# A change to a kernel

A Trainium2 kernel in raw Bass. Each change is traced through the code before it is run; then its result is given, and at the end why.

## The inputs

From the reference program:

~~~python
kernel_name = 'mk_macaron_d1_jaxref_r8_6c8691'
~~~

The reference program's inputs, by name, type and shape:

~~~text
L0_attn_x: float32 [2, 1024, 128]
L0_attn_Wq: float32 [128, 128]
L0_attn_Wk: float32 [128, 128]
L0_attn_Wv: float32 [128, 128]
L0_attn_Wo: float32 [128, 128]
L0_ffn_Wqkv: float32 [6, 128, 3072]
L0_ffn_q_scale: float32 [6, 64]
L0_ffn_k_scale: float32 [6, 64]
L0_ffn_Wo: float32 [6, 1024, 128]
L0_ffn_ln_g: float32 [6, 128]
L0_ffn_ln_b: float32 [6, 128]
L0_ffn_W1: float32 [6, 128, 682]
L0_ffn_b1: float32 [6, 682]
L0_ffn_W2: float32 [6, 341, 128]
L0_ffn_b2: float32 [6, 128]
~~~

## The kernel

This version passes the check below. Parts that the changes do not touch are left out, as marked.

~~~python
from contextlib import ExitStack
import numpy as np
import concourse.bass as bass
from concourse import mybir
FP32 = mybir.dt.float32
BF16 = mybir.dt.bfloat16
INT32 = mybir.dt.int32
ALU = mybir.AluOpType
ACT = mybir.ActivationFunctionType
AX_X = mybir.AxisListType.X
P = 128
BATCH, SEQ, DIM = 2, 1024, 128
DEPTH, HEADS, DHEAD = 6, 16, 64
WINDOW = 32
INNER = HEADS * DHEAD
FF = int(DIM * 4 * 2 / 3)
FFB = [P, P, FF - 2 * P]
TILES = BATCH * SEQ // P
PAIRS = TILES // 2
TPB = SEQ // P
PADDED = WINDOW + SEQ
KEYS = 64 + WINDOW
QUAD = 4 * KEYS
BODIES = DEPTH * PAIRS
# ... lines 25 to 33 stand in the diff
SKIPPED = len(TURN) - len(FIRST_TURN)
def job(n, name):
    if isinstance(n, int) and n == 0:
        return FIRST_TURN.index(name)
    if isinstance(n, int) and n == BODIES:
        return len(TURN) * BODIES - SKIPPED + REST.index(name)
    return n * len(TURN) + (TURN.index(name) - SKIPPED)
def bank_of(n, name):
    if isinstance(n, int):
        return 5 + job(n, name) % 3
    return 5 + (TURN.index(name) - SKIPPED) % 3
# ... lines 45 to 52 stand in the diff
def known(eng, value):
    return value if isinstance(value, int) else eng.snap(value)
def pair_column(n):
    p = n % PAIRS
    return p * (2 * P) + p // (PAIRS // 2) * WINDOW + WINDOW
def over_turns(eng, body):
    body(0)
# ... lines 60 to 66 left out
class Rsqrt:
    def __init__(self, eng, done, count, x, xc, y, a, b):
        self.eng, self.done, self.count = eng, done, count
        self.x, self.xc, self.y, self.a, self.b = x, xc, y, a, b
        self.k = 0
    def step(self):
        e, k = self.eng, self.k
        if k:
            e.wait_ge(self.done, self.count + k)
        if k == 0:
            i = e.tensor_scalar(self.xc, self.x, 1e-24, None, ALU.max)
        elif k == 1:
            i = e.tensor_scalar(self.y.bitcast(INT32), self.xc.bitcast(INT32), -0.5, RSQRT_MAGIC, ALU.mult, ALU.add)
        elif k % 3 == 2:
            i = e.scalar_tensor_tensor(self.a, self.y, -0.5, self.y, ALU.mult, ALU.mult)
        elif k % 3 == 0:
            i = e.tensor_tensor(self.b, self.a, self.xc, ALU.mult)
        else:
            i = e.scalar_tensor_tensor(self.y, self.b, 1.5, self.y, ALU.add, ALU.mult)
        i.then_inc(self.done, 1)
        self.k += 1
    def rest(self):
        while self.k < STEPS:
            self.step()
def layernorm_to_columns(nc, base, xT, ident, psum, name):
    with ExitStack() as ctx:
        sb = lambda n, s: ctx.enter_context(nc.sbuf_tensor(f"{name}_{n}", s, FP32))
        sem = lambda n: ctx.enter_context(nc.semaphore(f"{name}_{n}"))
        centred, square = sb("centred", [P, TILES, DIM]), sb("square", [P, TILES, DIM])
        mean, var, varc = sb("mean", [P, TILES]), sb("var", [P, TILES]), sb("varc", [P, TILES])
        rstd, ta, tb = sb("rstd", [P, TILES]), sb("ta", [P, TILES]), sb("tb", [P, TILES])
        stats, newton, normed, turned, evacuated = (sem(x) for x in ("stats", "newton", "normed", "turned", "evacuated"))
# ... lines 99 to 132 left out
        sem = lambda n: ctx.enter_context(nc.semaphore(f"{name}_{n}"))
# ... lines 134 to 148 left out
def stack(nc, dram, const, xT, psum, name):
    ident, ident16, masks, tables = const["ident"], const["ident16"], const["masks"], const["tables"]
    inside = const["inside"]
    ctx = ExitStack()
    with ctx:
        def sb(n, shape, dt=FP32):
            return ctx.enter_context(nc.sbuf_tensor(f"{name}_{n}", shape, dt))
        def sem(n):
            return ctx.enter_context(nc.semaphore(f"{name}_{n}"))
        w_qkv = sb("w_qkv", [P, 3 * INNER])
# ... lines 159 to 166 left out
        squares = sb("squares", [P, 4, 512])
        norm2 = sb("norm2", [P, 2 * HEADS])
        norm2c = sb("norm2c", [P, 2 * HEADS])
        rnorm = sb("rnorm", [P, 2 * HEADS])
        na, nb = sb("na", [P, 2 * HEADS]), sb("nb", [P, 2 * HEADS])
# ... lines 172 to 174 left out
        qT = sb("qT", [P, 8, P])
        kT = sb("kT", [P, 2, 8, 2, WINDOW + P])
        v_tok = sb("v_tok", [P, 2, INNER])
# ... lines 178 to 195 left out
        hidden = sb("hidden", [P, 3, 2 * P])
        y2 = sb("y2", [P, 2 * P])
        proj_full, s_full, tr_full = sem("proj_full"), sem("s_full"), sem("tr_full")
        tr_evac, v_evac, squared, exp_done = sem("tr_evac"), sem("v_evac"), sem("squared"), sem("exp_done")
        zeroed = sem("zeroed")
        xs_done, max_done, s_sub, sum_done, rec_done = (sem(x) for x in ("xs_done", "max_done", "s_sub", "sum_done", "rec_done"))
        rotary_done, norm2_done, newton = sem("rotary_done"), sem("norm2_done"), sem("newton")
# ... lines 203 to 220 stand in the diff
            def load_wo(l):
                if not (isinstance(l, int) and l == 0):
                    wait(sp, tr_full, known(sp, job(PAIRS * l, "A*WO") + 1))
                sp.dma_start(w_o[:], dram["Wo"][bass.ds(l, 1), :, :].rearrange("o (j p) n -> p (o j) n", p=P)).then_inc(wo_loaded, 16)
            def load_ffn(l):
                wait(sp, x2_done, known(sp, PAIRS * l))
                sp.dma_start(w_1[:], dram["W1"][bass.ds(l, 1), :, :].rearrange("o p n -> p (o n)")).then_inc(ffn_loaded, 16)
                sp.dma_start(w_2[:, 0:2, :], dram["W2"][bass.ds(l, 1), 0:2 * P, :].rearrange("o (j p) n -> p (o j) n", p=P)).then_inc(ffn_loaded, 16)
                sp.dma_start(w_2[0:FFB[2], 2, :], dram["W2"][bass.ds(l, 1), 2 * P:FF, :].rearrange("o p n -> p (o n)")).then_inc(ffn_loaded, 16)
                sp.dma_start(ffn_cols[:], dram["ffn_cols"][bass.ds(l, 1), :, :].rearrange("o p n -> p (o n)")).then_inc(ffn_loaded, 16)
            def move_v(n, s):
                wait(sp, v_evac, 2 * (2 * n + s) + 2)
                now, before = v_tok[:, s, :], v_tok[:, 1 - s, :]
# ... lines 234 to 236 left out
            def layer(l, first, last):
# ... lines 238 to 240 left out
                    load_wo(l)
                move_v(n, 1)
                if not first:
                    load_ffn(l)
                with sp.Fori(1, PAIRS - 1) as p:
                    move_v(n + p, 0)
                    move_v(n + p, 1)
# ... lines 248 to 262 stand in the diff
            layer(0, True, False)
            with sp.Fori(1, DEPTH - 1) as l:
                layer(l, False, False)
            layer(DEPTH - 1, False, True)
        @block.tensor
        def _(pe):
# ... lines 269 to 326 stand in the diff
                    for b in range(2):
                        for h2 in range(2):
                            h = 8 * half + 2 * pr + h2
                            last = nc.tensor.matmul(
                                bank[64 * h2:64 * h2 + 64, pr * P + 64 * b:pr * P + 64 * b + 64],
                                v_win[:, 1 - s, b, h * DHEAD:(h + 1) * DHEAD],
                                pT[:, h // 4, h % 4 * P + 64 * b:h % 4 * P + 64 * b + 64],
                                start=True, stop=True, skip_group_check=True)
                last.then_inc(tr_full, 1)
            def times_wo(n):
                bank = tenant(n, "A*WO")
                pe.wait_ge(tr_evac, job(n, "A*OT1") + 1)
                pe.wait_ge(wo_loaded, (n - 1) // PAIRS * 16 + 16)
                for j in range(8):
# ... lines 341 to 347 stand in the diff
                last.then_inc(tr_full, 1)
            def ffn_columns(n):
                bank = tenant(n, "B*XN")
                pe.wait_ge(xn_done, n)
                for t in range(2):
                    last = nc.tensor.transpose(bank[:, t * P:(t + 1) * P], xn_tok[:, t, :], ident[:])
                last.then_inc(tr_full, 1)
            def ffn_up(n, j):
                bank = tenant(n, f"B*H{j}")
# ... lines 357 to 363 left out
            def ffn_down(n):
                bank = tenant(n, "B*FO")
                pe.wait_ge(hidden_done, 3 * n)
                for j, m in enumerate(FFB):
                    last = nc.tensor.matmul(bank[:, 0:2 * P], w_2[0:m, j, :], hidden[0:m, j, :], start=(j == 0), stop=(j == 2))
                last.then_inc(tr_full, 1)
            def turn(n):
                first = isinstance(n, int) and n == 0
                for s in range(2):
# ... lines 373 to 417 stand in the diff
            ffn_tokens(BODIES)
            ffn_columns(BODIES)
            for j in range(3):
                ffn_up(BODIES, j)
            ffn_down(BODIES)
        @block.scalar
        def _(act):
            def evac(n, name):
# ... lines 426 to 457 stand in the diff
                nc.scalar.activation(oT[:, 4 * half:4 * half + 4, (1 - s) * P:(2 - s) * P], bank.rearrange("p (j t) -> p j t", j=4),
                                     ACT.Copy).then_inc(tr_evac, 1)
            def evac_wo(n):
                bank = evac(n, "A*WO")
# ... lines 462 to 468 stand in the diff
                act.wait_ge(ffn_loaded, (n - 1) // PAIRS * 64 + 64)
                nc.scalar.activation(xnT[:], bank[:, 0:2 * P], ACT.Identity, bias=ffn_cols[:, 1:2], scale=ffn_cols[:, 0:1]).then_inc(tr_evac, 1)
            def evac_up(n, j):
                m = FFB[j]
                bank = evac(n, f"B*H{j}")
                wait(act, hidden_done, 3 * (n - 1))
                nc.scalar.activation(gate[0:m, j, :], bank[0:m, 2 * P:4 * P], ACT.Gelu, bias=ffn_cols[0:m, 5 + j:6 + j])
                nc.scalar.activation(up[0:m, j, :], bank[0:m, 0:2 * P], ACT.Identity, bias=ffn_cols[0:m, 2 + j:3 + j]).then_inc(tr_evac, 1)
            def evac_down(n):
                bank = evac(n, "B*FO")
                wait(act, x2_done, n - 1)
                nc.scalar.activation(y2[:], bank[:, 0:2 * P], ACT.Identity, bias=ffn_cols[:, 8:9]).then_inc(tr_evac, 1)
            def turn(n):
                first = isinstance(n, int) and n == 0
                for s in range(2):
# ... lines 484 to 527 stand in the diff
            evac_ffn_tokens(BODIES)
            evac_ffn_columns(BODIES)
            for j in range(3):
                evac_up(BODIES, j)
            evac_down(BODIES)
        @block.vector
        def _(dve):
            def shift(n, s):
# ... lines 536 to 546 stand in the diff
                                  ALU.subtract).then_inc(s_sub, 1)
            def sum_of(i, q):
                dve.wait_ge(exp_done, 4 * i + q + 1)
                dve.tensor_reduce(total[:, 4 * q:4 * q + 4], heads4(probs[:, q, :]), AX_X, ALU.add).then_inc(sum_done, 1)
            def invert_sum(i, q):
# ... lines 552 to 559 stand in the diff
                if c == 0:
                    dve.wait_ge(tables_done, i + 1)
                wait(dve, qk_normed, 4 * (i - 1) + c + 1)
                straight_c = straight[:, c, :].rearrange("p (h d) -> p h d", d=DHEAD)
# ... lines 564 to 584 stand in the diff
                dve.tensor_tensor(x1T[:, bass.ds(c, 2 * P)], y1[:], xT[:, bass.ds(c, 2 * P)], ALU.add).then_inc(x1_done, 1)
                dve.wait_ge(x1_done, n)
                dve.tensor_scalar(xs2[0:64, :], x1T[0:64, bass.ds(c, 2 * P)], 1.0, None, ALU.mult)
                dve.tensor_scalar(xs2[64:P, :], x1T[64:P, bass.ds(c - 1, 2 * P)], 1.0, None, ALU.mult).then_inc(xs2_done, 1)
# ... lines 589 to 595 stand in the diff
                if step == 1:
                    x = dve.tensor_scalar(lmean[:], lmean[:], -1.0 / DIM, None, ALU.mult)
                if step == 2:
                    x = dve.tensor_tensor(xc_tok[:], x_tok[:], spread(lmean[:], full), ALU.add)
                if step == 3:
                    x = dve.tensor_tensor(lsq[:], xc_tok[:], xc_tok[:], ALU.mult)
# ... lines 602 to 609 left out
            def layernorm_apply(n):
                dve.wait_ge(ln_newton, STEPS * n)
                dve.tensor_tensor(xn_tok[:], xc_tok[:], spread(rstd[:], [P, 2, P]), ALU.mult).then_inc(xn_done, 1)
            def gated(n, j):
                m = FFB[j]
                dve.wait_ge(tr_evac, job(n, f"B*H{j}") + 1)
                dve.tensor_tensor(hidden[0:m, j, :], up[0:m, j, :], gate[0:m, j, :], ALU.mult).then_inc(hidden_done, 1)
            def ffn_residual(n):
                c = pair_column(n - 1)
                dve.wait_ge(tr_evac, job(n, "B*FO") + 1)
                dve.tensor_tensor(xT[:, bass.ds(c, 2 * P)], y2[:], x1T[:, bass.ds(c, 2 * P)], ALU.add).then_inc(x2_done, 1)
            def turn(n):
                first = isinstance(n, int) and n == 0
                last = isinstance(n, int) and n == BODIES - 1
                for s in range(2):
# ... lines 625 to 696 stand in the diff
            dve.memset(x1T[:], 0.0).then_inc(zeroed, 1)
# ... lines 698 to 707 stand in the diff
            layernorm_rsqrt(BODIES).rest()
            layernorm_apply(BODIES)
            for j in range(3):
                gated(BODIES, j)
            ffn_residual(BODIES)
        @block.gpsimd
        def _(pool):
            def fold(i, n, s):
                pool.wait_ge(scales_loaded, i // TILES * 16 + 16)
                wait(pool, norm2_done, 4 * (i - 1))
                at = (n % (TPB // 2) * 2 + s) * (4 * DHEAD)
                pool.tensor_tensor(turn_tables[:, s, :], tables[:, bass.ds(at, 4 * DHEAD)], qk_scales[:], ALU.mult).then_inc(tables_done, 1)
            def normalise(i, q):
                pool.wait_ge(rec_done, 4 * i + q + 1)
                pool.tensor_tensor(heads4(probs_n[:, q, :]), heads4(probs[:, q, :]),
                                   spread(rtotal[:, 4 * q:4 * q + 4], [P, 4, KEYS]), ALU.mult).then_inc(probs_normed, 1)
            def add(i, c):
# ... lines 725 to 733 stand in the diff
            def turn(n):
                first = isinstance(n, int) and n == 0
                last = isinstance(n, int) and n == BODIES - 1
                for s in range(2):
                    i = 2 * n + s
# ... lines 739 to 758 stand in the diff
    ident, ident16, masks = const["ident"], const["ident16"], const["masks"]
    HD = DIM // HEADS
    BLOCKS = 2 * TILES
    ctx = ExitStack()
    with ctx:
        def sb(n, shape, dt=FP32):
            return ctx.enter_context(nc.sbuf_tensor(f"wa_{n}", shape, dt))
        def sem(n):
            return ctx.enter_context(nc.semaphore(f"wa_{n}"))
# ... lines 768 to 783 left out
        loaded, kv_full, kv_evac, q_spread = sem("loaded"), sem("kv_full"), sem("kv_evac"), sem("q_spread")
        s_full, max_done, s_sub, exp_done = sem("s_full"), sem("max_done"), sem("s_sub"), sem("exp_done")
        sum_done, rec_done, probs_normed = sem("sum_done"), sem("rec_done"), sem("probs_normed")
# ... lines 787 to 794 left out
        def _(sp):
# ... lines 796 to 798 left out
        def _(pe):
# ... lines 800 to 814 left out
            def scores(t, s, q):
                wait(pe, s_sub, 4 * t + q - 1)
                pe.wait_ge(q_spread, t + 1)
                mask = masks[:, bass.ds(t // 2 % (TPB // 2) * QUAD, QUAD)] if s == 0 else masks[:, QUAD:2 * QUAD]
                nc.tensor.matmul(s_bank(q), ident16[:], mask, start=True, stop=False, skip_group_check=True)
                for h in range(4):
                    for b in range(2):
                        last = nc.tensor.matmul(s_bank(q)[64 * b:64 * b + 64, h * KEYS:(h + 1) * KEYS],
                                                q_heads[:, s, 4 * q + h, 64 * b:64 * b + 64],
                                                k_tile[:, s, 64 * b:64 * b + KEYS], start=False, stop=True, skip_group_check=True)
                last.then_inc(s_full, 1)
            def turn_probs(t, q):
                wait(pe, p_evac, 4 * t + q - 1)
                pe.wait_ge(probs_normed, 4 * t + q + 1)
                for h in range(4):
                    last = nc.tensor.transpose(psum[0:KEYS, 2 + q % 2, h * P:(h + 1) * P], probs_n[:, q, h * KEYS:(h + 1) * KEYS], ident[:])
                last.then_inc(p_turned, 1)
# ... lines 832 to 871 left out
            def exps(t, q):
                act.wait_ge(s_sub, 4 * t + q + 1)
                wait(act, probs_normed, 4 * (t - 1) + q + 1)
                nc.scalar.activation(probs[:, q, :], shifted[:, q, :], ACT.Exp).then_inc(exp_done, 1)
            def evac_p(t, q):
                act.wait_ge(p_turned, 4 * t + q + 1)
                nc.scalar.activation(pT[:, q, :], psum[0:KEYS, 2 + q % 2, :], ACT.Copy).then_inc(p_evac, 1)
# ... lines 879 to 935 left out
            def normalise(t, q):
                pool.wait_ge(rec_done, 4 * t + q + 1)
                wait(pool, p_turned, 4 * (t - 1) + q + 1)
                pool.tensor_tensor(heads4(probs_n[:, q, :]), heads4(probs[:, q, :]),
                                   spread(rtotal[:, 4 * q:4 * q + 4], [P, 4, KEYS]), ALU.mult).then_inc(probs_normed, 1)
# ... lines 941 to 954 left out
def macaron(nc, dram, out):
    ctx = ExitStack()
    with ctx:
        def sb(n, shape, dt=FP32):
            return ctx.enter_context(nc.sbuf_tensor(n, shape, dt))
# ... lines 960 to 963 left out
            "masks": sb("masks", [P, TPB // 2 * QUAD], BF16), "tables": sb("tables", [P, TPB * 4 * DHEAD]),
            "inside": sb("inside", [P, TPB // 2]),
        }
        psum = ctx.enter_context(nc.psum_tensor("psum", [P, 8, 512], FP32))
# ... lines 968 to 998 left out
    half = np.arange(0, DHEAD, 2, dtype=f)
# ... lines 1000 to 1005 left out
    scale = (base_scale[None, :].astype(f) ** power[:, None].astype(f)).astype(f)
    scale = np.concatenate([scale, scale], -1)
# ... lines 1008 to 1032 left out
    for part in range(2):
# ... lines 1034 to 1043 left out
        "inside": np.tile(np.arange(TPB // 2) > 0, (P, 1)).astype(np.float32),
# ... lines 1045 to 1047 left out
    dram = {n: nc.dram_tensor(f"in_{n}", v.shape, mybir.dt.from_np(v.dtype), kind="ExternalInput").ap() for n, v in arrays.items()}
# ... lines 1049 to 1052 left out
~~~

## The check

Each version is built for the chip and then run in the instruction-level simulator with its race detector on. The run must end, and the outputs must be finite and agree with the reference within bounds. A version can fail by a data race, a semaphore race, a deadlock, NaN or inf, wrong values, a read of memory that it has not written, or a refusal by the build. The simulator fills memory that was never written with NaN and refuses most reads of bytes that still belong to an earlier tile.

## Change 1, to the kernel above

~~~diff
--- before.py
+++ after.py
@@ -25,9 +25,10 @@
 MASKED = -1.0e30
 RSQRT_MAGIC = float(0x5F3759DF)
 STEPS = 11
-CHUNKS = ["q0", "k0", "q1", "k1", "v0", "v1"]
-TURN_A = ["*PT2", "*OT0", "*PT3", "*OT1", "*WO", "QT0", "KT0", "QT1", "KT1", "*XT", "PT0", "PT1"]
-TURN_B = ["PT2", "OT0", "PT3", "*XN", "OT1", "*H0", "*H1", "*H2", "QT0", "KT0", "QT1", "KT1", "*FO", "PT0", "PT1"]
+CHUNKS = ["q0", "k0", "v0", "q1", "k1", "v1"]
+TURN_A = ["*QT1", "*KT1", "*PT0", "*PT1", "*OT0", "QT0", "KT0", "*PT2", "*PT3", "*OT1", "*WO"]
+TURN_B = ["QT1", "KT1", "*XT", "PT0", "PT1", "OT0", "QT0", "KT0", "*XN", "PT2", "PT3", "*H0", "*H1", "*H2",
+          "OT1", "*FO"]
 TURN = ["A" + x for x in TURN_A] + ["B" + x for x in TURN_B]
 FIRST_TURN = [x for x in TURN if "*" not in x]
 REST = [x for x in TURN if "*" in x]
@@ -45,8 +46,6 @@
 assert len(TURN) % 3 == 0
 def of_tile_before(s, name):
     return "B" + name if s else "A*" + name
-def end_of_part_before(n, s, name):
-    return job(n, "A" + name) if s else (n - 1) * len(TURN) + (TURN.index("B" + name) - SKIPPED)
 def wait(eng, sem, value):
     if not (isinstance(value, int) and value <= 0):
         eng.wait_ge(sem, value)
@@ -203,18 +202,18 @@
         kprev_done, x1_done, xs2_done, ln_done, xn_done = (sem(x) for x in ("kprev_done", "x1_done", "xs2_done", "ln_done", "xn_done"))
         hidden_done, x2_done, ln_newton = sem("hidden_done"), sem("x2_done"), sem("ln_newton")
         tables_done, probs_normed, qk_added, qk_normed = (sem(x) for x in ("tables_done", "probs_normed", "qk_added", "qk_normed"))
-        loaded = {x: sem(x + "_loaded") for x in "qkv"}
+        loaded = [sem("first_heads_loaded"), sem("last_heads_loaded")]
         scales_loaded, wo_loaded, ffn_loaded, v_moved = (sem(x) for x in ("scales_loaded", "wo_loaded", "ffn_loaded", "v_moved"))
         block = ctx.enter_context(nc.Block())
         def s_bank(q):
             return psum[:, 3 + q % 2, 0:QUAD]
         @block.sync
         def _(sp):
-            def load_columns(l, part):
-                at = slice(part * INNER, (part + 1) * INNER)
+            def load_half(l, half):
                 if not (isinstance(l, int) and l == 0):
-                    sp.wait_ge(proj_full, known(sp, 6 * TILES * l - 6 + (3, 4, 6)[part]))
-                sp.dma_start(w_qkv[:, at], dram["Wqkv"][bass.ds(l, 1), :, at].rearrange("o p n -> p (o n)")).then_inc(loaded["qkv"[part]], 16)
+                    sp.wait_ge(proj_full, known(sp, 6 * TILES * l - 3 + 3 * half))
+                view = lambda ap: ap.rearrange("p (t h n) -> p t h n", t=3, h=2)[:, :, half, :]
+                sp.dma_start(view(w_qkv[:]), view(dram["Wqkv"][bass.ds(l, 1), :, :].rearrange("o p n -> (o p) n"))).then_inc(loaded[half], 16)
             def load_scales(l):
                 wait(sp, tables_done, known(sp, TILES * l))
                 sp.dma_start(qk_scales[:], dram["qk_scales"][bass.ds(l, 1), :, :].rearrange("o p n -> p (o n)")).then_inc(scales_loaded, 16)
@@ -248,15 +247,12 @@
                 move_v(n + PAIRS - 1, 0)
                 if not last:
                     load_scales(l + 1)
-                    load_columns(l + 1, 0)
-                    load_columns(l + 1, 1)
+                    load_half(l + 1, 0)
+                    load_half(l + 1, 1)
                 move_v(n + PAIRS - 1, 1)
-                if not last:
-                    load_columns(l + 1, 2)
-            load_columns(0, 0)
-            load_columns(0, 1)
+            load_half(0, 0)
             load_scales(0)
-            load_columns(0, 2)
+            load_half(0, 1)
             load_wo(0)
             load_ffn(0)
             sp.wait_ge(zeroed, 2)
@@ -269,58 +265,53 @@
             def project(i, par, c):
                 if c == 0:
                     pe.wait_ge(xs_done, i + 1)
-                at = {"v": 2 * INNER, "q": 0, "k": INNER}[CHUNKS[c][0]] + 512 * int(CHUNKS[c][1])
-                if c == 0:
-                    wait(pe, norm2_done, 4 * i)
-                elif c < 3:
-                    wait(pe, v_evac, 2 * (i - 1) + c)
+                what, half = CHUNKS[c][0], int(CHUNKS[c][1])
+                at = {"q": 0, "k": INNER, "v": 2 * INNER}[what] + 512 * half
+                if what == "v":
+                    wait(pe, v_evac, 2 * i + half)
                 else:
-                    wait(pe, norm2_done, 4 * i + c - 2)
-                if CHUNKS[c][1] == "0":
-                    pe.wait_ge(loaded[CHUNKS[c][0]], i // TILES * 16 + 16)
+                    wait(pe, norm2_done, 4 * i + 2 * half + c % 3 - 1)
+                if what == "q":
+                    pe.wait_ge(loaded[half], i // TILES * 16 + 16)
                 nc.tensor.matmul(psum[:, c % 3, :], xs[:, par, :], w_qkv[:, at:at + 512],
                                  start=True, stop=True).then_inc(proj_full, 1)
             def scores(n, s, q):
-                i = 2 * n + s
+                i, par = (2 * n + s, s) if q < 2 else (2 * n + s - 1, 1 - s)
                 wait(pe, s_sub, 4 * i + q - 1)
                 if q == 0:
                     pe.wait_ge(tr_evac, job(n, "AB"[s] + "KT0") + 1)
                     wait(pe, kprev_done, i)
                 if q == 2:
-                    pe.wait_ge(tr_evac, job(n, "AB"[s] + "KT1") + 1)
-                mask = masks[:, bass.ds(n % (TPB // 2) * QUAD, QUAD)] if s == 0 else masks[:, QUAD:2 * QUAD]
+                    pe.wait_ge(tr_evac, job(n, of_tile_before(s, "KT1")) + 1)
+                mask = masks[:, bass.ds(n % (TPB // 2) * QUAD, QUAD)] if par == 0 else masks[:, QUAD:2 * QUAD]
                 nc.tensor.matmul(s_bank(q), ident16[:], mask, start=True, stop=False, skip_group_check=True)
                 for pr in range(2):
                     for b in range(2):
                         last = nc.tensor.matmul(
                             s_bank(q)[64 * b:64 * b + 64, pr * 2 * KEYS:(pr + 1) * 2 * KEYS],
-                            qT[:, 2 * q + pr, 64 * b:64 * b + 64], kT[:, s, 2 * q + pr, :, 64 * b:64 * b + KEYS],
+                            qT[:, 2 * q + pr, 64 * b:64 * b + 64], kT[:, par, 2 * q + pr, :, 64 * b:64 * b + KEYS],
                             start=False, stop=True, skip_group_check=True)
                 last.then_inc(s_full, 1)
             def tenant(n, name):
                 wait(pe, tr_evac, job(n, name) - 2)
                 return psum[:, bank_of(n, name), :]
             def turn_qk(n, s, what, half):
-                name = "AB"[s] + what + str(half)
+                name, i = ("AB"[s] + what + "0", 2 * n + s) if half == 0 else (of_tile_before(s, what + "1"), 2 * n + s - 1)
                 bank = tenant(n, name)
-                c = CHUNKS.index(what[0].lower() + str(half))
-                pe.wait_ge(qk_normed, 4 * (2 * n + s) + c + 1)
+                c = 2 * half + "QK".index(what[0])
+                pe.wait_ge(qk_normed, 4 * i + c + 1)
                 for j in range(4):
                     last = nc.tensor.transpose(bank[:, j * P:(j + 1) * P], qk[:, c, j * P:(j + 1) * P], ident[:])
                 last.then_inc(tr_full, 1)
             def turn_probs(n, s, q):
-                name, i = ("AB"[s] + f"PT{q}", 2 * n + s) if q < 2 else (of_tile_before(s, f"PT{q}"), 2 * n + s - 1)
-                bank = tenant(n, name)
-                pe.wait_ge(probs_normed, 4 * i + q + 1)
+                bank = tenant(n, of_tile_before(s, f"PT{q}"))
+                pe.wait_ge(probs_normed, 4 * (2 * n + s - 1) + q + 1)
                 for h in range(4):
                     last = nc.tensor.transpose(bank[0:KEYS, h * P:(h + 1) * P], probs_n[:, q, h * KEYS:(h + 1) * KEYS], ident[:])
                 last.then_inc(tr_full, 1)
             def times_v(n, s, half):
                 bank = tenant(n, of_tile_before(s, f"OT{half}"))
-                if half == 0:
-                    pe.wait_ge(tr_evac, end_of_part_before(n, s, "PT1") + 1)
-                else:
-                    pe.wait_ge(tr_evac, job(n, of_tile_before(s, "PT3")) + 1)
+                pe.wait_ge(tr_evac, job(n, of_tile_before(s, f"PT{2 * half + 1}")) + 1)
                 if half == 0:
                     pe.wait_ge(v_moved, 48 * (2 * n + s))
                 for pr in range(4):
@@ -341,7 +332,7 @@
                     last = nc.tensor.matmul(bank[:, 0:2 * P], w_o[:, j, :], oT[:, j, :], start=(j == 0), stop=(j == 7))
                 last.then_inc(tr_full, 1)
             def ffn_tokens(n):
-                bank = tenant(n, "A*XT")
+                bank = tenant(n, "B*XT")
                 pe.wait_ge(xs2_done, n)
                 for t in range(2):
                     last = nc.tensor.transpose(bank[:, t * P:(t + 1) * P], xs2[:, t * P:(t + 1) * P], ident[:])
@@ -373,45 +364,50 @@
                     i = 2 * n + s
                     before = not (first and s == 0)
                     ffn = not first and s == 1
-                    wo = not first and s == 0
                     project(i, s, 0)
                     project(i, s, 1)
                     if before:
+                        turn_qk(n, s, "QT", 1)
+                        turn_qk(n, s, "KT", 1)
+                    project(i, s, 2)
+                    if ffn:
+                        ffn_tokens(n)
+                    if before:
+                        turn_probs(n, s, 0)
+                        turn_probs(n, s, 1)
+                        scores(n, s, 2)
+                        times_v(n, s, 0)
+                        scores(n, s, 3)
+                    project(i, s, 3)
+                    project(i, s, 4)
+                    turn_qk(n, s, "QT", 0)
+                    turn_qk(n, s, "KT", 0)
+                    if ffn:
+                        ffn_columns(n)
+                    project(i, s, 5)
+                    if before:
                         turn_probs(n, s, 2)
-                    project(i, s, 2)
-                    if before:
-                        times_v(n, s, 0)
-                    project(i, s, 3)
-                    if before:
                         turn_probs(n, s, 3)
-                    project(i, s, 4)
-                    if ffn:
-                        ffn_columns(n)
-                    if before:
-                        times_v(n, s, 1)
-                    project(i, s, 5)
-                    if wo:
-                        times_wo(n)
                     if ffn:
                         for j in range(3):
                             ffn_up(n, j)
-                    turn_qk(n, s, "QT", 0)
-                    turn_qk(n, s, "KT", 0)
-                    turn_qk(n, s, "QT", 1)
                     scores(n, s, 0)
-                    turn_qk(n, s, "KT", 1)
+                    if before:
+                        times_v(n, s, 1)
                     scores(n, s, 1)
-                    if wo:
-                        ffn_tokens(n)
+                    if s == 0 and not first:
+                        times_wo(n)
                     if ffn:
                         ffn_down(n)
-                    scores(n, s, 2)
-                    turn_probs(n, s, 0)
-                    scores(n, s, 3)
-                    turn_probs(n, s, 1)
             over_turns(pe, turn)
+            turn_qk(BODIES, 0, "QT", 1)
+            turn_qk(BODIES, 0, "KT", 1)
+            turn_probs(BODIES, 0, 0)
+            turn_probs(BODIES, 0, 1)
+            scores(BODIES, 0, 2)
+            times_v(BODIES, 0, 0)
+            scores(BODIES, 0, 3)
             turn_probs(BODIES, 0, 2)
-            times_v(BODIES, 0, 0)
             turn_probs(BODIES, 0, 3)
             times_v(BODIES, 0, 1)
             times_wo(BODIES)
@@ -426,32 +422,32 @@
                 act.wait_ge(tr_full, job(n, name) + 1)
                 return psum[:, bank_of(n, name), :]
             def evac_q(n, s, half):
-                bank = evac(n, "AB"[s] + f"QT{half}")
-                wait(act, s_full, 4 * (2 * n + s))
+                bank = evac(n, "AB"[s] + "QT0" if half == 0 else of_tile_before(s, "QT1"))
+                wait(act, s_full, 4 * (2 * n + s - 1 - half) + 2 * half + 2)
                 nc.scalar.activation(qT[:, 4 * half:4 * half + 4, :], bank.rearrange("p (j t) -> p j t", j=4),
                                      ACT.Copy).then_inc(tr_evac, 1)
             def evac_k(n, s, half):
-                bank = evac(n, "AB"[s] + f"KT{half}").rearrange("p (j t) -> p j t", j=4)
+                bank, par = (evac(n, "AB"[s] + "KT0"), s) if half == 0 else (evac(n, of_tile_before(s, "KT1")), 1 - s)
+                bank = bank.rearrange("p (j t) -> p j t", j=4)
                 act.wait_ge(zeroed, 2)
                 for h2 in range(2):
                     r = slice(64 * h2, 64 * h2 + 64)
-                    last = nc.scalar.activation(kT[r, s, 4 * half:4 * half + 4, h2, WINDOW:], bank[r], ACT.Copy)
+                    last = nc.scalar.activation(kT[r, par, 4 * half:4 * half + 4, h2, WINDOW:], bank[r], ACT.Copy)
                 last.then_inc(tr_evac, 1)
-            def evac_v(i, par, c):
-                act.wait_ge(proj_full, 6 * i + 5 + c)
+            def evac_v(i, par, half):
+                act.wait_ge(proj_full, 6 * i + 3 * half + 3)
                 wait(act, v_moved, 48 * i)
-                nc.scalar.activation(v_tok[:, par, 512 * c:512 * c + 512], psum[:, 1 + c, :], ACT.Copy).then_inc(v_evac, 1)
+                nc.scalar.activation(v_tok[:, par, 512 * half:512 * half + 512], psum[:, 2, :], ACT.Copy).then_inc(v_evac, 1)
             def square(i, c):
-                act.wait_ge(proj_full, 6 * i + c + 1)
+                act.wait_ge(proj_full, 6 * i + c + c // 2 + 1)
                 wait(act, norm2_done, 4 * (i - 1) + c + 1)
-                nc.scalar.activation(squares[:, c, :], psum[:, c % 3, :], ACT.Square).then_inc(squared, 1)
-            def exps(n, s, q):
-                i = 2 * n + s
+                nc.scalar.activation(squares[:, c, :], psum[:, c % 2, :], ACT.Square).then_inc(squared, 1)
+            def exps(i, q):
                 act.wait_ge(s_sub, 4 * i + q + 1)
                 wait(act, probs_normed, 4 * (i - 1) + q + 1)
                 nc.scalar.activation(probs[:, q, :], shifted[:, q, :], ACT.Exp, scale=8.0).then_inc(exp_done, 1)
             def evac_p(n, s, q):
-                bank = evac(n, "AB"[s] + f"PT{q}" if q < 2 else of_tile_before(s, f"PT{q}"))
+                bank = evac(n, of_tile_before(s, f"PT{q}"))
                 nc.scalar.activation(pT[:, q, :], bank[0:KEYS, :], ACT.Copy).then_inc(tr_evac, 1)
             def evac_o(n, s, half):
                 bank = evac(n, of_tile_before(s, f"OT{half}"))
@@ -462,7 +458,7 @@
                 wait(act, x1_done, n - 1)
                 nc.scalar.activation(y1[:], bank[:, 0:2 * P], ACT.Copy).then_inc(tr_evac, 1)
             def evac_ffn_tokens(n):
-                bank = evac(n, "A*XT")
+                bank = evac(n, "B*XT")
                 nc.scalar.activation(x_tok[:], bank[:, 0:2 * P].rearrange("p (t d) -> p t d", t=2), ACT.Copy).then_inc(tr_evac, 1)
             def evac_ffn_columns(n):
                 bank = evac(n, "B*XN")
@@ -484,44 +480,53 @@
                     i = 2 * n + s
                     before = not (first and s == 0)
                     ffn = not first and s == 1
-                    wo = not first and s == 0
                     square(i, 0)
+                    if before:
+                        exps(i - 1, 1)
                     square(i, 1)
                     if before:
+                        evac_q(n, s, 1)
+                        evac_k(n, s, 1)
+                    evac_v(i, s, 0)
+                    if ffn:
+                        evac_ffn_tokens(n)
+                    if before:
+                        evac_p(n, s, 0)
+                        evac_p(n, s, 1)
+                        exps(i - 1, 2)
+                        evac_o(n, s, 0)
+                    square(i, 2)
+                    if before:
+                        exps(i - 1, 3)
+                    square(i, 3)
+                    evac_q(n, s, 0)
+                    evac_k(n, s, 0)
+                    if ffn:
+                        evac_ffn_columns(n)
+                    evac_v(i, s, 1)
+                    if before:
                         evac_p(n, s, 2)
-                    square(i, 2)
-                    if before:
-                        evac_o(n, s, 0)
-                    square(i, 3)
-                    if before:
                         evac_p(n, s, 3)
-                    evac_v(i, s, 0)
-                    if ffn:
-                        evac_ffn_columns(n)
-                    if before:
-                        evac_o(n, s, 1)
-                    evac_v(i, s, 1)
-                    if wo:
-                        evac_wo(n)
                     if ffn:
                         for j in range(3):
                             evac_up(n, j)
-                    for half in range(2):
-                        evac_q(n, s, half)
-                        evac_k(n, s, half)
-                    exps(n, s, 0)
-                    if wo:
-                        evac_ffn_tokens(n)
+                    exps(i, 0)
+                    if before:
+                        evac_o(n, s, 1)
+                    if s == 0 and not first:
+                        evac_wo(n)
                     if ffn:
                         evac_down(n)
-                    exps(n, s, 1)
-                    evac_p(n, s, 0)
-                    exps(n, s, 2)
-                    evac_p(n, s, 1)
-                    exps(n, s, 3)
             over_turns(act, turn)
+            exps(2 * BODIES - 1, 1)
+            evac_q(BODIES, 0, 1)
+            evac_k(BODIES, 0, 1)
+            evac_p(BODIES, 0, 0)
+            evac_p(BODIES, 0, 1)
+            exps(2 * BODIES - 1, 2)
+            evac_o(BODIES, 0, 0)
+            exps(2 * BODIES - 1, 3)
             evac_p(BODIES, 0, 2)
-            evac_o(BODIES, 0, 0)
             evac_p(BODIES, 0, 3)
             evac_o(BODIES, 0, 1)
             evac_wo(BODIES)
@@ -536,11 +541,10 @@
                 c = pair_column(n) + s * P
                 dve.tensor_scalar(xs[0:64, s, :], xT[0:64, bass.ds(c, P)], 1.0, None, ALU.mult)
                 dve.tensor_scalar(xs[64:P, s, :], xT[64:P, bass.ds(c - 1, P)], 1.0, None, ALU.mult).then_inc(xs_done, 1)
-            def top_of(n, s, q):
-                dve.wait_ge(s_full, 4 * (2 * n + s) + q + 1)
+            def top_of(i, q):
+                dve.wait_ge(s_full, 4 * i + q + 1)
                 dve.tensor_reduce(top[:, 4 * q:4 * q + 4], heads4(s_bank(q)), AX_X, ALU.max).then_inc(max_done, 1)
-            def subtract_top(n, s, q):
-                i = 2 * n + s
+            def subtract_top(i, q):
                 dve.wait_ge(max_done, 4 * i + q + 1)
                 wait(dve, exp_done, 4 * (i - 1) + q + 1)
                 dve.tensor_tensor(heads4(shifted[:, q, :]), heads4(s_bank(q)), spread(top[:, 4 * q:4 * q + 4], [P, 4, KEYS]),
@@ -552,8 +556,8 @@
                 dve.wait_ge(sum_done, 4 * i + q + 1)
                 wait(dve, probs_normed, 4 * (i - 1) + q + 1)
                 dve.reciprocal(rtotal[:, 4 * q:4 * q + 4], total[:, 4 * q:4 * q + 4]).then_inc(rec_done, 1)
-            def rotate(i, par, c):
-                bank = psum[:, c % 3, :].rearrange("p (h d) -> p h d", d=DHEAD)
+            def rotate(i, par, c, between=lambda count: None):
+                bank = psum[:, c % 2, :].rearrange("p (h d) -> p h d", d=DHEAD)
                 t = turn_tables[:, par, :].rearrange("p (f d) -> p f d", f=4)
                 cos, sin = t[:, 2 * (c % 2), :], t[:, 2 * (c % 2) + 1, :]
                 dve.wait_ge(squared, 4 * i + c + 1)
@@ -564,21 +568,24 @@
                 crossed_c = crossed[:, c, :].rearrange("p (h d) -> p h d", d=DHEAD)
                 hd = DHEAD // 2
                 dve.tensor_tensor(straight_c, bank, cos.unsqueeze(1).broadcast_to([P, 8, DHEAD]), ALU.mult)
+                between(1)
                 for lo, hi in ((0, hd), (hd, 0)):
                     x = dve.tensor_tensor(crossed_c[:, :, lo:lo + hd], bank[:, :, hi:hi + hd],
                                           sin[:, lo:lo + hd].unsqueeze(1).broadcast_to([P, 8, hd]), ALU.mult)
                 x.then_inc(rotary_done, 1)
-                wait(dve, newton, STEPS * i)
+                between(1)
+                wait(dve, newton, STEPS * (2 * (i - 1) + c // 2 + 1))
                 dve.tensor_reduce(norm2[:, 8 * c:8 * c + 8], squares[:, c, :].rearrange("p (h d) -> p h d", d=DHEAD),
                                   AX_X, ALU.add).then_inc(norm2_done, 1)
-            def norms(i):
-                dve.wait_ge(norm2_done, 4 * i + 4)
-                return Rsqrt(dve, newton, STEPS * i, norm2[:], norm2c[:], rnorm[:], na[:], nb[:])
+            def norms(i, half):
+                dve.wait_ge(norm2_done, 4 * i + 2 * half + 2)
+                at = slice(HEADS * half, HEADS * half + HEADS)
+                return Rsqrt(dve, newton, STEPS * (2 * i + half), norm2[:, at], norm2c[:, at], rnorm[:, at], na[:, at], nb[:, at])
             def previous_keys(n, s):
-                dve.wait_ge(tr_evac, job(n, "AB"[s] + "KT1") + 1)
-                keep = 1.0 if s == 0 else inside[:, bass.ds((n + 1) % (TPB // 2), 1)]
-                dve.tensor_scalar(kT[:, 1 - s, :, :, 0:WINDOW].rearrange("p j h t -> p (j h) t"),
-                                  kT[:, s, :, :, P:P + WINDOW].rearrange("p j h t -> p (j h) t"), keep, None, ALU.mult).then_inc(kprev_done, 1)
+                dve.wait_ge(tr_evac, job(n, of_tile_before(s, "KT1")) + 1)
+                keep = 1.0 if s == 1 else inside[:, bass.ds(n % (TPB // 2), 1)]
+                dve.tensor_scalar(kT[:, s, :, :, 0:WINDOW].rearrange("p j h t -> p (j h) t"),
+                                  kT[:, 1 - s, :, :, P:P + WINDOW].rearrange("p j h t -> p (j h) t"), keep, None, ALU.mult).then_inc(kprev_done, 1)
             def attention_residual(n):
                 c = pair_column(n - 1)
                 dve.wait_ge(tr_evac, job(n, "A*WO") + 1)
@@ -589,7 +596,7 @@
             def layernorm(n, step):
                 full = [P, 2, P]
                 if step == 0:
-                    dve.wait_ge(tr_evac, job(n, "A*XT") + 1)
+                    dve.wait_ge(tr_evac, job(n, "B*XT") + 1)
                     x = dve.tensor_reduce(lmean[:], x_tok[:], AX_X, ALU.add)
                 else:
                     dve.wait_ge(ln_done, 6 * (n - 1) + step)
@@ -625,72 +632,97 @@
                     i = 2 * n + s
                     before = not (first and s == 0)
                     ffn = not first and s == 1
-                    wo = not first and s == 0
+                    rotate(i, s, 0)
+                    if ffn:
+                        attention_residual(n)
+                    if before:
+                        sum_of(i - 1, 1)
+                    if not (last and s == 1):
+                        shift(n + s, 1 - s)
+                    if before:
+                        invert_sum(i - 1, 1)
+                    rotate(i, s, 1)
+                    roots = norms(i, 0)
+                    roots.step()
+                    if before:
+                        previous_keys(n, s)
+                        roots.step()
+                        top_of(i - 1, 2)
+                        roots.step()
+                    if ffn:
+                        layernorm(n, 0)
+                    roots.step()
+                    if before:
+                        subtract_top(i - 1, 2)
+                    if ffn:
+                        layernorm(n, 1)
+                    roots.step()
+                    if ffn:
+                        layernorm(n, 2)
+                    roots.step()
+                    if before:
+                        top_of(i - 1, 3)
+                    roots.step()
+                    if ffn:
+                        layernorm(n, 3)
+                    roots.step()
+                    if before:
+                        subtract_top(i - 1, 3)
+                    roots.step()
+                    if ffn:
+                        layernorm(n, 4)
+                    roots.step()
+                    if before:
+                        sum_of(i - 1, 2)
+                    roots.rest()
+                    if ffn:
+                        layernorm(n, 5)
+                    if before:
+                        invert_sum(i - 1, 2)
                     root = layernorm_rsqrt(n) if ffn else None
                     def root_steps(count):
                         for _ in range(count if ffn else 0):
                             root.step()
-                    rotate(i, s, 0)
-                    root_steps(2)
-                    if not (last and s == 1):
-                        shift(n + s, 1 - s)
                     root_steps(1)
-                    if before:
-                        sum_of(i - 1, 2)
-                        root_steps(1)
-                        invert_sum(i - 1, 2)
-                    rotate(i, s, 1)
+                    rotate(i, s, 2, root_steps)
                     root_steps(1)
                     if before:
                         sum_of(i - 1, 3)
                         root_steps(1)
                         invert_sum(i - 1, 3)
                     root_steps(1)
-                    rotate(i, s, 2)
+                    rotate(i, s, 3, root_steps)
                     root_steps(1)
+                    roots = norms(i, 1)
+                    roots.step()
                     root_steps(1)
-                    rotate(i, s, 3)
-                    roots = norms(i)
-                    for _ in range(2):
-                        roots.step()
-                        root_steps(1)
+                    roots.step()
+                    root_steps(1)
                     roots.step()
                     if ffn:
                         layernorm_apply(n)
+                    roots.step()
+                    roots.step()
+                    top_of(i, 0)
+                    roots.step()
+                    roots.step()
+                    subtract_top(i, 0)
+                    roots.step()
+                    if ffn:
+                        gated(n, 0)
+                    roots.step()
+                    if ffn:
+                        gated(n, 1)
+                    roots.step()
+                    top_of(i, 1)
                     roots.rest()
-                    if wo:
-                        attention_residual(n)
-                    if ffn:
-                        for j in range(3):
-                            gated(n, j)
-                    top_of(n, s, 0)
-                    subtract_top(n, s, 0)
-                    top_of(n, s, 1)
-                    if not (last and s == 1):
-                        previous_keys(n, s)
-                    subtract_top(n, s, 1)
-                    if wo:
-                        layernorm(n, 0)
+                    if ffn:
+                        gated(n, 2)
+                    subtract_top(i, 1)
                     sum_of(i, 0)
-                    if wo:
-                        layernorm(n, 1)
+                    if ffn:
+                        ffn_residual(n)
                     invert_sum(i, 0)
-                    top_of(n, s, 2)
-                    if wo:
-                        layernorm(n, 2)
-                    subtract_top(n, s, 2)
-                    if wo:
-                        layernorm(n, 3)
-                    sum_of(i, 1)
-                    if wo:
-                        layernorm(n, 4)
-                    invert_sum(i, 1)
-                    top_of(n, s, 3)
-                    if wo:
-                        layernorm(n, 5)
-                    subtract_top(n, s, 3)
-                    if ffn:
-                        ffn_residual(n)
             dve.memset(kT[:], 0.0).then_inc(zeroed, 1)
             dve.memset(v_tok[:], 0.0).then_inc(zeroed, 1)
             dve.memset(norm2[:], 1.0).then_inc(zeroed, 1)
@@ -698,10 +730,16 @@
             dve.wait_ge(zeroed, 4)
             shift(0, 0)
             over_turns(dve, turn)
-            sum_of(2 * BODIES - 1, 2)
-            invert_sum(2 * BODIES - 1, 2)
-            sum_of(2 * BODIES - 1, 3)
-            invert_sum(2 * BODIES - 1, 3)
+            end = 2 * BODIES - 1
+            sum_of(end, 1)
+            invert_sum(end, 1)
+            top_of(end, 2)
+            subtract_top(end, 2)
+            top_of(end, 3)
+            subtract_top(end, 3)
+            for q in (2, 3):
+                sum_of(end, q)
+                invert_sum(end, q)
             attention_residual(BODIES)
             for step in range(6):
                 layernorm(BODIES, step)
@@ -725,9 +763,9 @@
                 pool.wait_ge(rotary_done, 4 * i + c + 1)
                 pool.tensor_tensor(straight[:, c, :], straight[:, c, :], crossed[:, c, :], ALU.add).then_inc(qk_added, 1)
             def scale(i, c):
-                if c == 0:
-                    pool.wait_ge(newton, STEPS * i + STEPS)
-                    pool.wait_ge(qk_added, 4 * i + 4)
+                if c % 2 == 0:
+                    pool.wait_ge(newton, STEPS * (2 * i + c // 2 + 1))
+                    pool.wait_ge(qk_added, 4 * i + c + 2)
                 pool.tensor_tensor(qk[:, c, :].rearrange("p (h d) -> p h d", d=DHEAD),
                                    straight[:, c, :].rearrange("p (h d) -> p h d", d=DHEAD),
                                    spread(rnorm[:, 8 * c:8 * c + 8], [P, 8, DHEAD]), ALU.mult).then_inc(qk_normed, 1)
@@ -739,20 +777,24 @@
                     before = not (first and s == 0)
                     add(i, 0)
                     if before:
+                        normalise(i - 1, 1)
+                    add(i, 1)
+                    scale(i, 0)
+                    scale(i, 1)
+                    if before:
                         normalise(i - 1, 2)
-                    add(i, 1)
+                    add(i, 2)
                     if before:
                         normalise(i - 1, 3)
-                    add(i, 2)
                     add(i, 3)
-                    for c in range(4):
-                        scale(i, c)
                     if not (last and s == 1):
                         fold(i + 1, n + s, 1 - s)
+                    scale(i, 2)
+                    scale(i, 3)
                     normalise(i, 0)
-                    normalise(i, 1)
             fold(0, 0, 0)
             over_turns(pool, turn)
+            normalise(2 * BODIES - 1, 1)
             normalise(2 * BODIES - 1, 2)
             normalise(2 * BODIES - 1, 3)
 def window_attention(nc, dram, const, base, xT, psum):
~~~

### Trace

1. Hunks in order.
- Lists: `CHUNKS` becomes q0,k0,v0,q1,k1,v1; `TURN_A` has 11 names, `TURN_B` 16; `end_of_part_before` goes.
- Sync: `loaded` per half of the heads; `load_half` replaces three `load_columns`.
- Tensor: projection waits, score parities, transposes, turn order; the score half for q=2,3 moves into the next tile's turn.
- Scalar: matching evacuations, `square` on banks 0/1, `evac_v` on bank 2.
- Vector: `norms` in two halves (newton 22 per tile), `previous_keys` for the current tile, new order.
- GpSimd: scale in two halves, new order. Tails on Tensor, Scalar, Vector and GpSimd.

2. Job counters. 11+16=27, divisible by 3. Stars: 9 in A, 6 in B, so SKIPPED=15; FIRST_TURN has 12. Turn 0 uses jobs 0..11; job(1,"A*QT1")=27-15=12. PE for s=0 issues QT1,KT1,PT0,PT1,OT0,QT0,KT0,PT2,PT3,OT1,WO: the A list. For s=1: QT1,KT1,XT,PT0,PT1,OT0,QT0,KT0,XN,PT2,PT3,H0..H2,OT1,FO: the B list. ACT evacuates in the same orders. In turn 0 the s=1 names such as "BQT1" are unstarred and exist. The tail follows REST. `tenant` waits `job - 2`, freeing the bank three jobs back. Closed.

3. Projection banks `c % 3`. q0 waits 4i-1 (q1 of tile i-1, bank 0), k0 4i, q1 4i+1, k1 4i+2. v0 waits v_evac 2i, v1 2i+1, both bank 2. `square` waits 6i + 1,2,4,5, the positions of q0,k0,q1,k1; `evac_v` waits 6i+3 and 6i+6. Does norm2_done cover the bank reads? The Vector reads precede that reduce on a strict-FIFO engine (the Trainium skill's PSUM page), and the Scalar read precedes through `squared`. Closed.

4. Weight loads. Half 0 of layer l waits 96l-3, half 1 waits 96l: exactly the last tile's first and second three projections. Columns t*1024+512*half match `at`. The `(o p)` merge has o of size 1. One DMA of 16 per half per layer, so no partial increments mix. Could SP stall before `move_v(last,1)`? Projection 5 of that tile needs v0's evacuation, which needs v_moved 48i, the moves up to the previous tile, issued before the loads. No cycle.

5. Does `times_v` half 1, now after projection 5, meet a move? In turn i it reads parity 1-s, tile i-1. The body of `move_v` is partly left out. Moving tile i+1 waits for both its v evacuations, whose projections follow this `times_v` in PE order. v_moved cannot be met early: move i waits v_evac 2i+2, and `evac_v(i,0)` waits 48i. Closed for the printed lines.

6. Scores. For q≥2, i is the previous tile with par 1-s; wait 4i+1 for q=2 means its q0 was subtracted; for the next tile's q=0, 4i-1 means q2 of the tile before. The PE sequence 2,3,0,1 keeps s_full in tile order. Masks follow par. The tail `scores(BODIES,0,2)` uses par 1 and tile 2*BODIES-1.

7. qT: half 0 waits s_full 4(i-1)+2, the scores 0,1 that read qT[0:4]. Half 1 in turn i waits 4(i-2)+4, all scores of tile i-2. At (0,1,0) this is 2, at (0,1,1) it is 0. Correct.

8. kT. `previous_keys` in turn i waits KT1 of tile i-1, reads kT[1-s] tail, writes kT[s] head. The old head readers, scores of tile i-2, precede that transpose on PE. q=0 waits kprev_done i, the count after turn i. `keep` becomes 1.0 for s=1 and inside[n%4] for s=0, formerly inside[(n+1)%4] one tile earlier: same value. May `evac_k` half 0 overwrite the tail while `previous_keys` of turn i-1 reads it? It waits on qk_normed, newton of tile i, which Vector issues later. Closed; half 1 writes kT[1-s,4:8] by the same chain one turn longer.

9. Norms. Half slices 0:16 and 16:32 match `8*c`. newton bases are 11(2i+half); norm2's wait 11(2(i-1)+c//2+1) is -11 and 0 for i=0, skipped. Each `Rsqrt` reaches 11 by `rest()`. rnorm of tile i overwrites what scale(i-1,c) read: `rotate(i,c)` waited qk_normed 4(i-1)+c+1 for both c of that half. `scale` waits 11(2i+c//2+1) and qk_added 4i+c+2. Closed.

10. Are LayerNorm root steps complete before `layernorm_apply`? Counting: 1, two inside rotate 2, 1, 1, 1, two inside rotate 3, 1, 1, 1 = 11. Its wait is STEPS*n. Complete, no twelfth step.

11. qk WAR: scale(i,2) follows newton half 1, hence projection 3 of tile i, which PE issues after QT1/KT1 of tile i-1. scale(i,0) follows projection 0, after QT0/KT0 of i-1. probs_n: normalise(i,0) follows scores(i,0), issued after the PT0 of tile i-1 earlier in the turn. pT, oT follow PE order likewise. Closed.

12. Deadlock walk, middle B turn. Vector: rotate 0, residual (WO evacuated in A), sum/invert 1; GpSimd normalise 1 after add 0; PE then PT1. Vector previous_keys waits KT1, whose scale finished the preceding turn. top 2 waits scores 2, after PT0/PT1; ACT evacuates both before exps 2. top 3 waits scores 3, after times_v 0, needing only PT1's evacuation and moves. rotate 2 waits square 2, after evac_o 0. sum 3 waits exps 3, after square 2 on ACT. PT3 waits normalise 3, before add 3. layernorm_apply comes before top(i,0), so XN, H0..H2 and scores 0 can run. Does newton half 1, stretched over top(i,1), block scores(i,1)? PE needs only half 0 there; QT1 is next turn. ffn_down follows gated 2, which comes before Vector's wait for FO. ACT exps(i,0) waits only sub 0. No cycle.

13. Tail. ACT exps 1, q, k, p0, p1, exps 2, o0, exps 3; Vector top/sub 2 and 3 before sums; GpSimd normalise 1,2,3. PE scores 3 needs p1's evacuation, which needs normalise 1 from sum 1, issued first. Ends. First tile: negative waits are skipped by `wait`.

14. WAR of moved FFN parts: xs2 is rewritten in turn n+1 after A*WO, which PE issues after the earlier B*XT; x_tok is rewritten after xs2_done n, after Vector's earlier reads. xs for the next tile is written after rotate(i,0), whose projection follows projection 5 of tile i-1. load_ffn waits x2_done 8l, still reached in turn 8l's B part without later moves. Closed.

15. Weighing: the riskiest new access is `previous_keys` beside the split kT evacuations, closed by `dve.wait_ge(tr_evac, job(n, of_tile_before(s, "KT1")) + 1)` and `wait(pe, kprev_done, i)`. Counters, banks and orders agree, so a pass is forecast; what remains open is the unprinted `move_v` and loop lines.

Verdict before the run: it passes the check (chance of passing: 88 in 100).

### Result

The version passed the check.

## Why change 1 passed

A near version deadlocked:

~~~text
DeadlockException: Deadlock detected!
simulate(): machine quiescent with 10 timeline(s) still parked — deadlock:
  Core 0: DVE waits for an instruction of its own.
  The program has branches, so an instruction said to be still to come may never run.
  Core 0: DVE is stuck at I-2646 (TensorTensor, kernel.py:619): f1_ln_newton (Sem130) is 9 and must be >= 11. DVE I-2579 (TensorScalarPtr, kernel.py:76) adds 1 on each pass of its loop, and DVE is stuck in that loop at I-2646; 28 more instructions would add to it.
[cut]
~~~

From that version to this one:

~~~diff
--- before.py
+++ after.py
@@ -696,8 +696,12 @@
                     roots = norms(i, 1)
                     roots.step()
+                    root_steps(1)
+                    roots.step()
+                    root_steps(1)
+                    roots.step()
                     if ffn:
                         layernorm_apply(n)
-                    for _ in range(4):
-                        roots.step()
+                    roots.step()
+                    roots.step()
                     top_of(i, 0)
                     roots.step()
~~~

The easiest break is the LayerNorm square root, spread over the Vector order. `layernorm_apply` waits `dve.wait_ge(ln_newton, STEPS * n)` with `STEPS = 11`. Each `root.step()` adds one, and no `rest()` is called on that root inside the turn, so the interleaved calls must total 11.

In the `ffn` part the passing code gives 1 before `rotate(i, s, 2, root_steps)`, 2 in its two `between(1)` calls, 1 after it, 1 between `sum_of(i - 1, 3)` and `invert_sum(i - 1, 3)`, 1 after that, 2 inside rotate 3 and 1 after it: 9. The two `root_steps(1)` among the `roots.step()` calls after `norms(i, 1)` make 11.

The near version lacks exactly those two calls. Its Vector engine stopped at `f1_ln_newton` "is 9 and must be >= 11", waiting "for an instruction of its own": the missing increments could come only from later Vector instructions behind the wait. The rule comes from the code, and the message confirms the count.

The other reordered parts rest on tile-indexed waits, such as `tr_evac` on `KT1` and `kprev_done` for the keys. The passing run shows no fault there in the simulator. A chip run is not run.

The trace in hindsight. The forecast was right, and step 10 decided it: its sum 1+2+1+1+1+2+1+1+1 = 11 is the count the near version missed by two. The final step named `previous_keys` as riskiest, while the near run failed at the count of step 10.

One false item: step 12 says "ACT exps(i,0) waits only sub 0". `exps` also has `wait(act, probs_normed, 4 * (i - 1) + q + 1)`, here 4(i-1)+1, which `normalise(i - 1, 0)` meets in the turn before, so the conclusion stands.

Steps 4 and 5 lean on the left-out part of `move_v`. The pass settles that doubt for the simulator only.

To carry over. When a stepped routine is interleaved by hand with other work on one engine, add up its steps, including those issued through callbacks, before the wait for its full count; a shortfall makes an in-order engine wait for itself.
